# A change to a kernel

A Trainium2 kernel in Tile for eight cores. Each change is traced through the code before it is run; then its result is given, and at the end why.

## The inputs

From the reference program:

~~~python
kernel_name = 'mk_adj_preln_d2_adj_r2_7d0e90'
~~~

The reference program's inputs, by name, type and shape, before any split over the cores:

~~~text
x: bfloat16 [16, 512, 128]
adj: bfloat16 [512, 512]
L0_gnn_alpha_train: bfloat16 [512]
L0_gnn_w: bfloat16 [128, 128]
L0_gnn_d: bfloat16 [128]
L0_gnn_fc_in_w: bfloat16 [128, 128]
L0_gnn_fc_in_b: bfloat16 [128]
L1_gnn_Wc: bfloat16 [128, 128]
L1_gnn_bc: bfloat16 [128]
L1_gnn_g1: bfloat16 [128]
L1_gnn_be1: bfloat16 [128]
L1_gnn_Wq: bfloat16 [128, 128]
L1_gnn_Wk: bfloat16 [128, 128]
L1_gnn_Wv: bfloat16 [128, 128]
L1_gnn_Wo: bfloat16 [128, 128]
L1_gnn_bo: bfloat16 [128]
L1_gnn_g2: bfloat16 [128]
L1_gnn_be2: bfloat16 [128]
L1_gnn_W1: bfloat16 [128, 256]
L1_gnn_b1: bfloat16 [256]
L1_gnn_W2: bfloat16 [256, 128]
L1_gnn_b2: bfloat16 [128]
L1_gnn_g3: bfloat16 [128]
L1_gnn_be3: bfloat16 [128]
~~~

## The kernel

This version passes the check below.

~~~python
import contextlib
from math import comb
import concourse.bass as bass
from concourse import mybir
from concourse.replica_groups import get_cc_xor_peer_info
BF = mybir.dt.bfloat16
F = mybir.dt.float32
ALU = mybir.AluOpType
ACTF = mybir.ActivationFunctionType
AX = mybir.AxisListType
DT = 0.125
EPS = 1e-5
NEG = -30000.0
N_EIG = 6
def input_shard_spec():
    return {"x": (("core_a", "core_b", "hbm"), None, None)}
def kernel(tc, ins, outs):
    nc = tc.nc
    I = {k.replace("L0_gnn_", "a_").replace("L1_gnn_", ""): v for k, v in ins.items()}
    x_d, adj_d, out = I["x"], I["adj"], outs[0]
    V, S, G, P, SP = nc.vector, nc.scalar, nc.gpsimd, nc.tensor, nc.sync
    with (
        tc.sbuf_pool(name="cst", bufs=1) as cst,
        tc.sbuf_pool(name="wk", bufs=2) as wk,
        tc.psum_pool(name="ps", bufs=2) as ps,
        tc.psum_pool(name="pacc", bufs=1) as pacc,
        contextlib.ExitStack() as phase,
    ):
        phase.enter_context(tc.block(schedule_with_timeline_sim=True))
        def T(shape, dt=BF, name=None):
            return cst.tile(shape, dt, name=name)
        def W(shape, dt=BF, name=None, bufs=2):
            return wk.tile(shape, dt, name=name, bufs=bufs)
        def PS(shape, dt=F, tag="m"):
            return ps.tile(shape, dt, name=tag, tag=tag)
        def PX(shape, dt=F, tag="po"):
            return pacc.tile(shape, dt, name=tag, tag=tag)
        S.preload_act_table_set("natural_log_exp_and_others")
        pid = nc.partition_id()
        hi, lo2 = pid // 2, (pid % 2) * 2
        idn = T([128, 128], name="idn")
        G.memset(idn[:], 1.0)
        G.affine_select(out=idn[:], in_=idn[:], compare_op=ALU.is_equal, fill=0.0, base=0,
                        pattern=[[-1, 128]], channel_multiplier=1)
        xs = T([128, 2, 4, 128], name="xs")
        A = T([128, 4, 512], name="A")
        xv = x_d[:, :, :].rearrange("b (p t) d -> p b t d", t=4)
        av = adj_d[:, :].rearrange("(p t) m -> p t m", t=4)
        ac = T([128, 4], name="ac")
        w0 = T([128, 128], name="w0")
        colb = T([128, 10], name="colb")
        Wf = T([128, 128], name="Wf")
        def col(ap, i, n=1, eng=None):
            (eng or SP).dma_start(out=colb[:, i:i + n], in_=ap.rearrange("(k p) -> p k", p=128))
        SP.dma_start(out=A[:, 0:2], in_=av[:, 0:2])
        S.dma_start(out=A[:, 2:4], in_=av[:, 2:4])
        SP.dma_start(out=ac[:], in_=I["a_alpha_train"][:].rearrange("(p t) -> p t", t=4))
        S.dma_start(out=w0[:], in_=I["a_w"][:, :])
        col(I["a_d"][:], 0, eng=S)
        SP.dma_start(out=xs[:, 0], in_=xv[:, 0])
        SP.dma_start(out=xs[:, 1], in_=xv[:, 1])
        SP.dma_start(out=Wf[:], in_=I["a_fc_in_w"][:, :])
        col(I["a_fc_in_b"][:], 1)
        col(I["g1"][:], 2)
        col(I["be1"][:], 3)
        Wm = {}
        for n in ("Wc", "Wk", "Wq", "Wv", "Wo"):
            Wm[n] = T([128, 128], name=n)
            SP.dma_start(out=Wm[n][:], in_=I[n][:, :])
        rowt = T([128, 128], name="rowt")
        G.memset(rowt[:], 0.0)
        bro = T([128, 2, 128], name="bro")
        G.memset(bro[:], 0.0)
        col(I["g2"][:], 4)
        col(I["be2"][:], 5)
        col(I["b1"][:], 6, 2)
        SP.dma_start(out=bro[0:1, 0], in_=I["bc"][:].unsqueeze(0))
        SP.dma_start(out=bro[0:1, 1], in_=I["bo"][:].unsqueeze(0))
        SP.dma_start(out=rowt[0:1], in_=I["b2"][:].unsqueeze(0))
        SP.dma_start(out=rowt[1:2], in_=I["be2"][:].unsqueeze(0))
        W1 = T([128, 256], name="W1")
        SP.dma_start(out=W1[:], in_=I["W1"][:, :])
        W2 = T([128, 2, 128], name="W2")
        SP.dma_start(out=W2[:], in_=I["W2"][:, :].rearrange("(k p) d -> p k d", p=128))
        g3 = T([128, 128], name="g3")
        be3 = T([128, 128], name="be3")
        colf = T([128, 10], F, name="colf")
        warm = T([128, 512], name="warm")
        V.memset(warm[:], 0.0)
        nsel = T([128, 4, 128], name="nsel")
        V.memset(nsel[:], 0.0)
        ones = T([128, 128], name="ones")
        V.memset(ones[:], 1.0)
        epst = T([128, 1], F, name="epst")
        V.memset(epst[:], EPS)
        onef = T([128, 128], F, name="onef")
        V.memset(onef[:], 1.0)
        wps = PS([128, 512])
        for i in range(10):
            P.matmul(wps[:], lhsT=warm[:, 0:128], rhs=warm[:], start=True, stop=True)
        cc_ = T([128, 4], F, name="cc")
        V.tensor_scalar(cc_[:], ac[:], -1.0, 80.0, ALU.mult, ALU.min)
        S.activation(cc_[:], cc_[:], ACTF.Exp)
        V.tensor_scalar(cc_[:], cc_[:], 1.0, 2.0 / DT, ALU.add, ALU.mult)
        V.reciprocal(cc_[:], cc_[:])
        cch = T([128, 1], F, name="cch")
        V.tensor_copy(cch[:], cc_[:, bass.ds(hi, 1)])
        CIc = T([128, 128], name="CIc")
        V.tensor_scalar_mul(CIc[:], idn[:], cch[:, 0:1])
        nidn = T([128, 128], name="nidn")
        V.tensor_scalar_mul(nidn[:], idn[:], -1.0)
        V.tensor_copy(nsel[:, bass.ds(hi, 1), :], nidn[:].unsqueeze(1))
        CI = T([128, 4, 128], name="CI")
        for t in range(4):
            V.tensor_scalar_mul(CI[:, t], idn[:], cc_[:, t:t + 1])
        ccb = cc_[:].unsqueeze(2).to_broadcast([128, 4, 128])
        Av = A[:].rearrange("p t (q s) -> p t s q", s=4)
        Ah = T([128, 512], name="Ah")
        V.tensor_copy(Ah[:].unsqueeze(1), A[:, bass.ds(hi, 1), :])
        V.tensor_copy(colf[:, 0:1], colb[:, 0:1])
        dcl = T([128, 1], F, name="dcl")
        V.tensor_scalar(dcl[:], colf[:, 0:1], 0.0, 1.0, ALU.max, ALU.min)
        wp = PS([128, 128], BF)
        P.transpose(wp[:], w0[:], idn[:])
        wT = T([128, 128], name="wT")
        S.copy(wT[:], wp[:])
        wTd = T([128, 128], name="wTd")
        V.tensor_scalar(wTd[:], wT[:], dcl[:, 0:1], DT, ALU.mult, ALU.mult)
        R = T([128, 9, 128], name="R")
        G.tensor_copy(R[:, 0], idn[:])
        qp = PS([128, 128])
        P.matmul(qp[:], lhsT=wTd[:], rhs=wT[:], start=True, stop=True)
        V.scalar_tensor_tensor(R[:, 1], idn[:], 1.0 - DT, qp[:], ALU.mult, ALU.add)
        Ahv = Ah[:].rearrange("p (q s) -> p s q", s=4)
        p = PS([128, 4, 128], F, "s")
        for s in range(4):
            P.matmul(p[:, s], lhsT=Ahv[:, s], rhs=CIc[:], start=True, stop=False)
            P.matmul(p[:, s], lhsT=nsel[:, s], rhs=CIc[:], start=False, stop=True)
        for i in range(7):
            P.matmul(wps[:], lhsT=warm[:, 0:128], rhs=warm[:], start=True, stop=True)
        d_ = T([128, 4, 128], name="d1")
        V.tensor_tensor(d_[:], p[:], ccb, ALU.mult)
        P2g = T([128, 8, 2, 128], name="P2g")
        P3g = T([128, 8, 2, 128], name="P3g")
        hh = []
        for i in range(2):
            p = PS([128, 4, 128], F, "s")
            for m in range(4):
                for k in range(4):
                    P.matmul(p[:, m], lhsT=Av[:, k, m], rhs=d_[:, k], start=k == 0, stop=False)
                P.matmul(p[:, m], lhsT=nidn[:], rhs=d_[:, m], start=False, stop=True)
            h = T([128, 2, 128], name=f"Ph{i}")
            S.copy(h[:], p[:, bass.ds(lo2, 2), :])
            hh.append(h)
            if i == 0:
                d_ = T([128, 4, 128], name="d2")
                V.tensor_tensor(d_[:], p[:], ccb, ALU.mult)
        with tc.collective(replica_groups=[list(range(8))], shared_outs=[P2g[:], P3g[:]], sems=2) as cc:
            for i, (g, h) in enumerate(((P2g, hh[0]), (P3g, hh[1]))):
                cc.remote_dma_broadcast_einops(g[:].rearrange("p r s c -> p r (s c)"), h[:].rearrange("p s c -> p (s c)"),
                                               remote_sem=cc.sems[i], repeat="R p f -> S p R f")
            for i, g in enumerate((P2g, P3g)):
                cc.wait_inc(cc.sems[i], 16, acquire=[g[:]])
        def gt(g, s, n):
            return g[:, 2 * n + s // 2, s % 2]
        def gr(g, s):
            return g[:].rearrange("p (n h) s c -> p n h s c", h=2)[:, :, s // 2, s % 2]
        for a, lo, n in ((1, 1, 1), (2, 1, 2), (4, 1, 4)):
            p = PS([128, n, 128])
            P.matmul(p[:], lhsT=R[:, a], rhs=R[:, lo:lo + n], start=True, stop=True)
            V.tensor_copy(R[:, a + 1:a + 1 + n], p[:])
        AT = T([128, 4, 4, 128], name="AT")
        S2 = T([128, 4, 4, 128], name="S2")
        MB = T([128, 4, 512], name="MB")
        for s in range(4):
            p = PX([128, 4, 128], BF, "psm" if s % 2 else "po")
            for t in range(4):
                P.transpose(p[:, t], Av[:, t, s], idn[:])
            S.copy(AT[:, s], p[:])
            (V if s % 2 else G).tensor_tensor(S2[:, s], AT[:, s], Av[:, s], ALU.add)
        v = W([128, 4], name="v")
        V.memset(v[:], 1.0)
        irho = T([128, 1], F, name="irho")
        for it in range(N_EIG + 1):
            p = PX([128, 4])
            for j in range(4):
                for i in range(4):
                    P.matmul(p[:, j:j + 1], lhsT=S2[:, i, j], rhs=v[:, i:i + 1], start=i == 0, stop=i == 3)
            if it == N_EIG:
                break
            if it == 0:
                y = T([128, 4], F, name="y0")
                V.tensor_copy(y[:], p[:])
                tot = PX([128, 4])
                P.matmul(tot[:], lhsT=onef[:], rhs=y[:], start=True, stop=True)
                rt = T([128, 1], F, name="rtot")
                V.tensor_reduce(rt[:], tot[:], AX.X, ALU.add)
                V.tensor_scalar_mul(rt[:], rt[:], 1.0 / 512.0)
                V.reciprocal(irho[:], rt[:])
                p = y
            v = W([128, 4], name="v")
            V.tensor_scalar_mul(v[:], p[:], irho[:, 0:1])
        qd = T([128, 2, 4], F, name="qd")
        V.tensor_tensor(qd[:, 0], p[:], v[:], ALU.mult)
        V.tensor_tensor(qd[:, 1], v[:], v[:], ALU.mult)
        qs = T([128, 2], F, name="qs")
        V.tensor_reduce(qs[:], qd[:], AX.X, ALU.add)
        lp = PX([128, 2])
        P.matmul(lp[:], lhsT=onef[:], rhs=qs[:], start=True, stop=True)
        ld = T([128, 2], F, name="ld")
        V.tensor_copy(ld[:], lp[:])
        den = T([128, 1], F, name="den")
        V.scalar_tensor_tensor(den[:], ld[:, 1:2], 2e-8, ld[:, 0:1], ALU.mult, ALU.add)
        V.reciprocal(den[:], den[:])
        lam2 = T([128, 1], F, name="lam2")
        V.scalar_tensor_tensor(lam2[:], ld[:, 1:2], 4.0, den[:], ALU.mult, ALU.mult)
        def stats(src, mv, t0=0):
            st = W([128, 4, 6], F, name="st")
            for t in range(4):
                V.bn_stats(st[:, t], src[:, t])
            for t in range(4):
                V.bn_aggr(mv[:, t0 + t], st[:, t])
        def rstd_act(mv, n):
            ve = W([128, n], F, name=f"ve{n}")
            S.activation(ve[:], mv[:, :, 1], ACTF.Ln, bias=epst[:, 0:1])
            y = W([128, n], F, name=f"rs{n}", bufs=4)
            S.activation(y[:], ve[:], ACTF.Exp, scale=-0.5)
            return y
        def transpose4(src, tag):
            p = PS([128, 4, 128], BF, tag)
            for t in range(4):
                P.transpose(p[:, t], src[:, t], idn[:])
            return p
        mv8 = T([128, 8, 2], F, name="mv8")
        for b in range(2):
            stats(xs[:, b], mv8, 4 * b)
        rs8 = rstd_act(mv8, 8)
        nm8 = T([128, 4], F, name="nm8")
        V.scalar_tensor_tensor(nm8[:], mv8[:, 4:8, 0], -1.0, rs8[:, 4:8], ALU.mult, ALU.mult)
        x0 = []
        x0T = []
        for b in range(2):
            o = W([128, 4, 128], name="x0n")
            for t in range(4):
                j = 4 * b + t
                if b == 0:
                    V.tensor_scalar(o[:, t], xs[:, b, t], mv8[:, j, 0:1], rs8[:, j:j + 1], ALU.subtract, ALU.mult)
                else:
                    S.activation(o[:, t], xs[:, b, t], ACTF.Relu, scale=rs8[:, j:j + 1], bias=nm8[:, t:t + 1])
            if b == 0:
                V.tensor_scalar_max(o[:], o[:], 0.0)
            x0.append(o)
            tp = transpose4(o, "m")
            xt = W([128, 4, 128], name="x0T")
            (S.copy if b == 0 else V.tensor_copy)(xt[:], tp[:])
            x0T.append(xt)
        PT = T([128, 4, 4, 128], name="PT")
        for s2 in range(2):
            p = PS([128, 2, 4, 128], F, "s")
            for i in range(2):
                s = 2 * s2 + i
                for t in range(4):
                    P.matmul(p[:, i, t], lhsT=Av[:, t, s], rhs=CI[:, t], start=True, stop=t != s)
                    if t == s:
                        P.matmul(p[:, i, t], lhsT=nidn[:], rhs=CI[:, t], start=False, stop=True)
            S.copy(PT[:, 2 * s2:2 * s2 + 2], p[:])
        sid = {}
        for c in (1, 7, 6, 5, 15, 4, 10, 20, 3, 35, 2, 21):
            sid[c] = T([128, 128], name=f"sid{c}")
            V.tensor_scalar_mul(sid[c][:], idn[:], DT * c)
        sWf = {1: Wf}
        for c in (8, 28, 56, 70):
            sWf[c] = T([128, 128], name=f"sWf{c}")
            V.tensor_scalar_mul(sWf[c][:], Wf[:], float(c))
        Gm = T([128, 9, 128], name="Gm")
        for grp in ((6, 7, 8), (3, 4, 5), (0, 1, 2)):
            p = PS([128, 3, 128])
            for i, j in enumerate(grp):
                P.matmul(p[:, i], lhsT=sWf[comb(8, j)][:], rhs=R[:, 8 - j], start=True, stop=j > 7)
                for k in range(0, 8 - j):
                    P.matmul(p[:, i], lhsT=sid[comb(j + k, j)][:], rhs=R[:, k], start=False, stop=k == 7 - j)
            S.copy(Gm[:, grp[0]:grp[0] + 3], p[:])
        UT = T([128, 4, 128], name="UT")
        Bm = T([128, 128], name="Bm")
        def bias_chain():
            V.tensor_copy(colf[:, 1:2], colb[:, 1:2])
            U = T([128, 4, 9], name="U")
            V.memset(U[:, :, 0], 1.0)
            for j in range(2):
                p = PX([128, 4], F, "psm")
                for n in range(4):
                    for m in range(4):
                        P.matmul(p[:, n:n + 1], lhsT=PT[:, m, n], rhs=U[:, m, j:j + 1], start=m == 0, stop=m == 3)
                V.tensor_copy(U[:, :, j + 1], p[:])
            for j in range(2):
                p = PX([128, 4, 3], F, "psm")
                for n in range(4):
                    for m in range(4):
                        P.matmul(p[:, n], lhsT=gt(P3g, m, n), rhs=U[:, m, 3 * j:3 * j + 3], start=m == 0, stop=m == 3)
                V.tensor_copy(U[:, :, 3 * j + 3:3 * j + 6], p[:])
            G.memset(UT[:], 0.0)
            p = PX([9, 4, 128], BF, "psm")
            for n in range(4):
                P.transpose(p[:, n], U[:, n], idn[:])
            V.tensor_copy(UT[0:9], p[:])
            bz = T([128, 9, 9], name="bz")
            G.memset(bz[:], 0.0)
            for j in range(9):
                G.tensor_scalar_mul(bz[:, j, j:j + 1], colf[:, 1:2], float(comb(8, j)))
            G.memset(Bm[:], 0.0)
            p = PX([9, 128], F, "psm")
            for j in range(9):
                P.matmul(p[:], lhsT=bz[:, j], rhs=R[:, 8 - j], start=j == 0, stop=j == 8)
            V.tensor_copy(Bm[0:9], p[:])
        r = [None, None]
        xr = [None, None]
        VT = [[x0T[b]] for b in range(2)]
        TAG = ("s", "m")
        def baby(b, src, nm):
            p = PS([128, 4, 128], F, TAG[b])
            for s in range(4):
                P.matmul(p[:], lhsT=x0[b][:, s], rhs=src(s), start=s == 0, stop=s == 3)
            t_ = W([128, 4, 128], name=nm)
            S.copy(t_[:], p[:])
            VT[b].append(t_)
        def stage(b, i):
            p = PS([128, 4, 128], F, TAG[b])
            for t in range(4):
                for k in range(3):
                    P.matmul(p[:, t], lhsT=VT[b][k][:, t], rhs=Gm[:, 3 * i + k], start=k == 0, stop=i == 2 and k == 2)
                if i == 0:
                    P.matmul(p[:, t], lhsT=UT[:, t], rhs=Bm[:], start=False, stop=False)
                    P.matmul(p[:, t], lhsT=idn[:], rhs=xs[:, b, t], start=False, stop=False)
                if i < 2:
                    for s in range(4):
                        P.matmul(p[:, t], lhsT=gt(P3g, s, t), rhs=r[b][:, s], start=False, stop=s == 3)
            if i > 0:
                r[b] = W([128, 4, 128], name=f"r{b}")
                (V.tensor_copy if b else S.copy)(r[b][:], p[:])
            else:
                xr[b] = p
        def l0(b):
            baby(b, lambda s: PT[:, s], "V1T")
            baby(b, lambda s: gr(P2g, s), "V2T")
            stage(b, 2)
            if b == 0:
                bias_chain()
            stage(b, 1)
            stage(b, 0)
        V.tensor_copy(colf[:, 2:8], colb[:, 2:8])
        SP.dma_start(out=g3[:], in_=I["g3"][:].partition_broadcast(128))
        SP.dma_start(out=be3[:], in_=I["be3"][:].partition_broadcast(128))
        Cm = T([128, 128], name="Cm")
        V.tensor_scalar_add(Cm[:], idn[:], -1.0 / 128.0)
        onesD = T([128, 128], name="onesD")
        G.memset(onesD[:], 1.0 / 128.0)
        blk = T([128, 128], name="blk")
        G.memset(blk[:], 0.0)
        for h in range(4):
            G.memset(blk[32 * h:32 * h + 32, 32 * h:32 * h + 32], 1.0)
        zer = T([128, 128], name="zer")
        G.memset(zer[:], 0.0)
        idf = T([128, 128], F, name="idf")
        G.tensor_copy(idf[:], idn[:])
        self_ = T([128, 4, 128], F, name="self")
        G.memset(self_[:], 0.0)
        for h in range(4):
            G.memset(self_[32 * h:32 * h + 1, h], 1.0)
        pw = T([128, 1], F, name="pw")
        G.memset(pw[:], -0.5)
        eps3 = T([128, 1], F, name="eps3")
        V.memset(eps3[:], EPS)
        tiny = T([128, 1], F, name="tiny")
        V.memset(tiny[:], 1e-37)
        def centre(w_ap, nm, k=1):
            m = T([128, k], F, name=nm + "_m")
            V.tensor_reduce(m[:], w_ap, AX.X, ALU.add)
            V.tensor_scalar_mul(m[:], m[:], 1.0 / 128.0)
            o = T([128, k, 128], name=nm + "_c")
            for i in range(k):
                V.tensor_scalar(o[:, i], w_ap[:, i], m[:, i:i + 1], None, ALU.subtract)
            return o
        Wcc = centre(Wm["Wc"][:].unsqueeze(1), "Wc")
        Woc = centre(Wm["Wo"][:].unsqueeze(1), "Wo")
        W2c = centre(W2[:], "W2", 2)
        broc = centre(bro[:], "bro", 2)
        ones4 = T([128, 512], name="ones4")
        G.memset(ones4[:], 1.0)
        r2c = centre(rowt[:].unsqueeze(1), "rw")
        rows4 = T([128, 4, 128], name="rows4")
        G.tensor_copy(rows4[:], r2c[:].to_broadcast([128, 4, 128]))
        W1g = T([128, 256], name="W1g")
        V.tensor_scalar_mul(W1g[:], W1[:], colf[:, 4:5])
        D2 = T([128, 128], name="D2")
        V.tensor_scalar_mul(D2[:], Cm[:], colf[:, 4:5])
        g3b = g3[:].unsqueeze(1)
        rowsg = T([128, 4, 128], name="rowsg")
        G.tensor_tensor(rowsg[:], rows4[:], g3b.to_broadcast([128, 4, 128]), ALU.mult)
        W2g = T([128, 2, 128], name="W2g")
        G.tensor_tensor(W2g[:], W2c[:], g3b.to_broadcast([128, 2, 128]), ALU.mult)
        D2g = T([128, 128], name="D2g")
        G.tensor_tensor(D2g[:], D2[:], g3[:], ALU.mult)
        bvec = T([128, 2], F, name="bvec")
        p = PX([128, 2], F, "psm")
        for k in range(2):
            P.matmul(p[:, k:k + 1], lhsT=W1[:, k * 128:(k + 1) * 128], rhs=colb[:, 5:6], start=True, stop=True)
        V.tensor_tensor(bvec[:], p[:], colf[:, 6:8], ALU.add)
        SCL = 1.0 / (32.0 ** 0.5)
        LIM = 80.0 / SCL
        xb3 = [None, None]
        last_exp = [None]
        fl = [None]
        def fill(n, src):
            for _ in range(n if fl[0] is not None else 0):
                P.matmul(fl[0][:], lhsT=zer[:], rhs=src, start=True, stop=True)
        def t_rstd(yT, nm, tag, after=None, act_sq=False):
            sq = W([128, 512], name="sq")
            if act_sq:
                S.activation(sq[:], yT[:], ACTF.Square)
            else:
                yb = W([128, 512], name="yb")
                V.tensor_copy(yb[:], yT[:])
                V.tensor_tensor(sq[:], yb[:], yb[:], ALU.mult)
            vp = PS([128, 512], F, tag)
            P.matmul(vp[:], lhsT=onesD[:], rhs=sq[:], start=True, stop=True)
            fill(6, sq[:])
            lg = W([128, 512], F, name="lg")
            ln = S.activation(lg[:], vp[:], ACTF.Ln, bias=eps3[:, 0:1])
            if after is not None:
                tc.add_manual_dep(ln.ins, after.ins.name, NOSYNC, reason="one table switch")
            last_exp[0] = S.activation(lg[:], lg[:], ACTF.Exp, scale=-0.5)
            o = W([128, 4, 128], name=nm)
            V.tensor_tensor(o[:].rearrange("p a b -> p (a b)"), yT[:], lg[:], ALU.mult)
            fill(3, o[:].rearrange("p a b -> p (a b)"))
            return o
        def l1_pre(b, tag):
            fl[0] = PX([128, 512]) if b == 0 else None
            mv = W([128, 4, 2], F, name="mv", bufs=4)
            stats(xr[b], mv)
            xc = W([128, 2, 128], F, name="xc")
            if b == 0:
                for t in (0, 1):
                    V.tensor_scalar(xc[:, t], xr[b][:, t], mv[:, t, 0:1], 0.0, ALU.subtract, ALU.max)
            rs = rstd_act(mv, 4)
            nm = W([128, 4], F, name="nm")
            if b == 0:
                V.scalar_tensor_tensor(nm[:], mv[:, :, 0], -1.0, rs[:], ALU.mult, ALU.mult)
            else:
                G.tensor_tensor(nm[:], mv[:, :, 0], rs[:], ALU.mult)
                G.tensor_scalar_mul(nm[:], nm[:], -1.0)
            xh = W([128, 4, 128], name="xh")
            for t in ((2, 3) if b == 0 else range(4)):
                S.activation(xh[:, t], xr[b][:, t], ACTF.Relu, scale=rs[:, t:t + 1], bias=nm[:, t:t + 1])
            if b == 0:
                for t in (0, 1):
                    V.tensor_scalar_mul(xh[:, t], xc[:, t], rs[:, t:t + 1])
            tp = transpose4(xh, tag)
            xhT = W([128, 4, 128], name="xhT")
            S.copy(xhT[:], tp[:])
            p = PS([128, 4, 128], F, tag)
            for s in range(4):
                P.matmul(p[:], lhsT=xh[:, s], rhs=AT[:, s], start=s == 0, stop=s == 3)
            xb3[b] = W([128, 4, 128], F, name="xb3")
            V.tensor_tensor(xb3[b][:], xr[b][:], be3[:].unsqueeze(1).to_broadcast([128, 4, 128]), ALU.add)
            xpT = W([128, 4, 128], name="xpT")
            V.scalar_tensor_tensor(xpT[:], p[:], lam2[:, 0:1], xhT[:], ALU.mult, ALU.subtract)
            z = PS([128, 512], F, tag)
            P.matmul(z[:], lhsT=broc[:, 0], rhs=ones4[:], start=True, stop=False)
            P.matmul(z[:], lhsT=Wcc[:, 0], rhs=xpT[:], start=False, stop=True)
            zn = t_rstd(z, "zn", tag, act_sq=True)
            x1T = W([128, 4, 128], name="x1T")
            hT = W([128, 4, 128], name="hT")
            S.activation(hT[:], zn[:], ACTF.Relu, scale=colf[:, 2:3], bias=colf[:, 3:4])
            fill(3, hT[:])
            V.tensor_tensor(x1T[:], hT[:], xhT[:], ALU.add)
            qT = W([128, 512], name="qT")
            kT = W([128, 512], name="kT")
            p = PS([128, 512], F, tag)
            P.matmul(p[:], lhsT=Wm["Wq"][:], rhs=x1T[:], start=True, stop=True)
            S.copy(qT[:], p[:])
            p = PS([128, 512], F, tag)
            P.matmul(p[:], lhsT=Wm["Wk"][:], rhs=x1T[:], start=True, stop=True)
            V.tensor_copy(kT[:], p[:])
            sqq = W([128, 2, 512], name="sqq")
            V.tensor_tensor(sqq[:, 0], qT[:], qT[:], ALU.mult)
            V.tensor_tensor(sqq[:, 1], kT[:], kT[:], ALU.mult)
            p = PS([128, 512], F, tag)
            for i in range(2):
                P.matmul(p[:], lhsT=blk[:], rhs=sqq[:, i], start=i == 0, stop=i == 1)
            fill(3, sqq[:, 1])
            mx = W([128, 1], F, name="mx")
            V.tensor_reduce(mx[:], p[:], AX.X, ALU.max)
            safe = W([128, 1], F, name="safe")
            V.tensor_single_scalar(safe[:], mx[:], LIM, ALU.is_le)
            qg = W([128, 512], name="qg")
            V.tensor_scalar_mul(qg[:], qT[:], safe[:, 0:1])
            vv = W([128, 4, 128], name="vv")
            p = PS([128, 4, 128], F, tag)
            for t in range(4):
                P.matmul(p[:, t], lhsT=x1T[:, t], rhs=Wm["Wv"][:], start=True, stop=True)
            S.copy(vv[:], p[:])
            return dict(x1T=x1T, qT=qT, kT=kT, qg=qg, vv=vv, safe=safe)
        def attn(b, c):
            qg, kT, vv = c["qg"], c["kT"], c["vv"]
            po = PX([128, 512], F, "po")
            psm = PX([128, 512], F, "psm")
            Ep = None
            for i in range(7 * b):
                P.matmul(psm[:], lhsT=zer[:], rhs=qg[:], start=i == 0, stop=False)
            for mt in range(4):
                E = W([128, 4, 512], name="E", bufs=3)
                sp = [PS([128, 2, 512], F, "s") for _ in range(2)]
                for h in range(4):
                    P.matmul(sp[h // 2][:, h % 2], lhsT=kT[32 * h:32 * h + 32, mt * 128:(mt + 1) * 128],
                             rhs=qg[32 * h:32 * h + 32, :], start=True, stop=True, tile_position=(32 * h, 0))
                if Ep is not None and mt < 3:
                    for h in range(3 if b == 0 else 1):
                        P.matmul(po[:], lhsT=zer[:], rhs=Ep[:, h], start=False, stop=False)
                Ep = E
                for hp in range(2):
                    last_exp[0] = S.activation(E[:, 2 * hp:2 * hp + 2], sp[hp][:], ACTF.Exp, scale=SCL)
                    V.tensor_tensor(E[:, 2 * hp:2 * hp + 2], E[:, 2 * hp:2 * hp + 2],
                                    MB[:, mt].unsqueeze(1).to_broadcast([128, 2, 512]), ALU.mult)
                for h in range(4):
                    P.matmul(po[32 * h:32 * h + 32, :], lhsT=vv[:, mt, 32 * h:32 * h + 32], rhs=E[:, h],
                             start=mt == 0, stop=mt == 3, tile_position=(0, 32 * h))
                for h in range(4):
                    P.matmul(psm[32 * h:32 * h + 32, :], lhsT=ones[:, 0:32], rhs=E[:, h],
                             start=mt == 0 and b == 0, stop=mt == 3, tile_position=(0, 32 * h))
            rc = W([128, 512], F, name="rc")
            S.activation(rc[:], psm[:], ACTF.Ln, bias=tiny[:, 0:1])
            last_exp[0] = S.activation(rc[:], rc[:], ACTF.Exp, scale=-1.0)
            V.tensor_tensor(c["oT"][:], po[:], rc[:], ALU.mult)
        def exact_attn(b, c):
            def masked(mask):
                mk = W([128, 512], F, name="mk")
                V.tensor_single_scalar(mk[:], mask, 0.0, ALU.is_gt)
                ng = W([128, 512], F, name="ng")
                V.tensor_scalar(ng[:], mk[:], -1.0, 1e9, ALU.add, ALU.mult)
                def one(p):
                    sm = W([128, 512], F, name="sm")
                    V.scalar_tensor_tensor(sm[:], p, SCL, mk[:], ALU.mult, ALU.mult)
                    V.tensor_tensor(sm[:], sm[:], ng[:], ALU.add)
                    return sm
                return one
            def heads(lhs, rhs, i):
                sp = [PS([128, 2, 512], F, "s") for _ in range(2)]
                for h in range(4):
                    P.matmul(sp[h // 2][:, h % 2], lhsT=lhs[32 * h:32 * h + 32, i * 128:(i + 1) * 128],
                             rhs=rhs[32 * h:32 * h + 32, :], start=True, stop=True, tile_position=(32 * h, 0))
                return [sp[h // 2][:, h % 2] for h in range(4)]
            Mx = W([128, 4, 128], F, name="Mx", bufs=1)
            V.memset(Mx[:], 0.0)
            for nt in range(4):
                mk = W([128, 4, 128], name="mkn")
                V.tensor_copy(mk[:], Av[:, nt])
                one = masked(mk[:].rearrange("p a b -> p (a b)"))
                for h, p in enumerate(heads(c["qT"], c["kT"], nt)):
                    V.tensor_reduce(Mx[:, nt, 32 * h:32 * h + 1], one(p)[:], AX.X, ALU.max)
            p = PS([128, 4, 128], F, "m")
            for nt in range(4):
                P.matmul(p[:, nt], lhsT=Mx[:, nt], rhs=idf[:], start=True, stop=True)
            RM = W([128, 512], F, name="RM", bufs=1)
            V.tensor_copy(RM[:], p[:].rearrange("p a b -> p (a b)"))
            MX = W([128, 4, 512], F, name="MX", bufs=1)
            for h in range(4):
                p = PS([128, 512], F, "m")
                P.matmul(p[:], lhsT=self_[:, h], rhs=RM[:], start=True, stop=True)
                V.tensor_copy(MX[:, h], p[:])
            po = PX([128, 512], F, "po")
            psm = PX([128, 512], F, "psm")
            for mt in range(4):
                one = masked(MB[:, mt])
                for h, p in enumerate(heads(c["kT"], c["qT"], mt)):
                    sm = one(p)
                    V.tensor_tensor(sm[:], sm[:], MX[:, h], ALU.subtract)
                    e = W([128, 512], name="ee")
                    last_exp[0] = S.activation(e[:], sm[:], ACTF.Exp)
                    for o_, l in ((po, c["vv"][:, mt, 32 * h:32 * h + 32]), (psm, ones[:, 0:32])):
                        P.matmul(o_[32 * h:32 * h + 32, :], lhsT=l, rhs=e[:], start=mt == 0, stop=mt == 3,
                                 tile_position=(0, 32 * h))
            rc = W([128, 512], F, name="rc")
            V.reciprocal(rc[:], psm[:])
            V.tensor_tensor(c["oT"][:], po[:], rc[:], ALU.mult)
        def mid(b, c, tag, after=None):
            y = PS([128, 512], F, tag)
            P.matmul(y[:], lhsT=broc[:, 1], rhs=ones4[:], start=True, stop=False)
            P.matmul(y[:], lhsT=Cm[:], rhs=c["x1T"][:], start=False, stop=False)
            P.matmul(y[:], lhsT=Woc[:, 0], rhs=c["oT"][:], start=False, stop=True)
            return t_rstd(y, "x2T", tag, after, after is None)
        def ffn(b, x2T, tag, after):
            mT = W([128, 2, 4, 128], name="mT")
            for k in range(2):
                p = PS([128, 4, 128], F, tag)
                P.matmul(p[:], lhsT=W1g[:, k * 128:(k + 1) * 128], rhs=x2T[:], start=True, stop=True)
                ge = S.activation(mT[:, k], p[:], ACTF.Gelu, bias=bvec[:, k:k + 1])
                tc.add_manual_dep(ge.ins, after.ins.name, NOSYNC, reason="one table switch")
            return mT, ge
        NOSYNC = mybir.DependencyInfo(mybir.DependencyClass.NoSync, mybir.DependencyReason.DATA)
        def table(name, after):
            t = S.preload_act_table_set(name)
            tc.add_manual_dep(t.ins, after.ins.name, NOSYNC, reason="one table switch")
            return t
        def tail(b, x2T, mT, o, tag, after=None):
            if tag == "s":
                yy = PS([128, 2, 4, 128], F, "s")
                y = [yy[:, 0, 0:2], yy[:, 1, 0:2]]
                yg = PS([128, 4, 128], F, "s")
            else:
                y = [PS([128, 2, 128], F, "m")[:] for _ in range(2)]
                yg = PX([128, 4, 128], F, "po")
            for hf in range(2):
                P.matmul(y[hf], lhsT=ones[:], rhs=rows4[:, 0:2], start=True, stop=False)
                for t in range(2):
                    P.matmul(y[hf][:, t], lhsT=x2T[:, 2 * hf + t], rhs=D2[:], start=False, stop=False)
            for k in range(2):
                for t in (2, 0, 3, 1):
                    P.matmul(y[t // 2][:, t % 2], lhsT=mT[:, k, t], rhs=W2c[:, k], start=False, stop=k == 1 and t % 2 == 1)
            P.matmul(yg[:], lhsT=ones[:], rhs=rowsg[:], start=True, stop=False)
            for t in range(4):
                P.matmul(yg[:, t], lhsT=x2T[:, t], rhs=D2g[:], start=False, stop=False)
            for t in range(4):
                for k in range(2):
                    P.matmul(yg[:, t], lhsT=mT[:, k, t], rhs=W2g[:, k], start=False, stop=k == 1 and t == 3)
            mv = W([128, 4, 2], F, name="mv", bufs=4)
            st = W([128, 2, 6], F, name="st2")
            jk = W([128, 2, 128], name="jk")
            for t in range(2):
                S.activation(jk[:, t], y[1][:, t], ACTF.Square, scale=128.0 ** -0.5, accum_out=mv[:, 2 + t, 1:2])
                V.bn_stats(st[:, t], y[0][:, t])
            for t in range(2):
                V.bn_aggr(mv[:, t], st[:, t])
            ve = W([128, 4], F, name="vet")
            rs = W([128, 4], F, name="rst")
            if after is None:
                G.tensor_scalar_add(ve[:], mv[:, :, 1], EPS)
                G.tensor_tensor(rs[:], ve[:], pw[:, 0:1].to_broadcast([128, 4]), ALU.pow)
            else:
                l = S.activation(ve[:], mv[:, :, 1], ACTF.Ln, bias=eps3[:, 0:1])
                tc.add_manual_dep(l.ins, after.ins.name, NOSYNC, reason="one table switch")
                S.activation(rs[:], ve[:], ACTF.Exp, scale=-0.5)
            for t in range(4):
                V.scalar_tensor_tensor(o[:, t], yg[:, t], rs[:, t:t + 1], xb3[b][:, t], ALU.mult, ALU.add)
        gath = [T([128, 8, 512], name=f"gath{b}") for b in range(2)]
        for b in range(2):
            G.memset(gath[b][:], 0.0)
        rmx = T([128, 4, 256], name="rmx")
        V.tensor_tensor(rmx[:], A[:, :, 0:256], A[:, :, 256:512], ALU.max)
        V.tensor_tensor(rmx[:, :, 0:128], rmx[:, :, 0:128], rmx[:, :, 128:256], ALU.max)
        V.tensor_tensor(rmx[:, :, 0:64], rmx[:, :, 0:64], rmx[:, :, 64:128], ALU.max)
        V.tensor_tensor(rmx[:, :, 0:32], rmx[:, :, 0:32], rmx[:, :, 32:64], ALU.max)
        V.tensor_tensor(rmx[:, :, 0:16], rmx[:, :, 0:16], rmx[:, :, 16:32], ALU.max)
        rm4 = T([128, 4], F, name="rm4")
        V.tensor_reduce(rm4[:], rmx[:, :, 0:16], AX.X, ALU.max)
        dmin = T([128, 1], F, name="dmin")
        V.tensor_reduce(dmin[:], rm4[:], AX.X, ALU.min)
        l0(0)
        C = [l1_pre(0, "s")]
        l0(1)
        for s in range(4):
            V.tensor_single_scalar(MB[:, s], AT[:, s].rearrange("p a b -> p (a b)"), 0.0, ALU.is_gt)
        C.append(l1_pre(1, "m"))
        ov = out[:, :, :].rearrange("(r b) (p t) d -> b p r (t d)", b=2, t=4)
        for b in range(2):
            C[b]["oT"] = W([128, 512], name="oT")
            C[b]["o"] = W([128, 4, 128], name="o")
        u = T([128, 1], F, name="u")
        V.tensor_tensor(u[:], C[0]["safe"][:], C[1]["safe"][:], ALU.mult)
        V.tensor_scalar(dmin[:], dmin[:], 0.0, None, ALU.is_gt)
        V.tensor_tensor(u[:], u[:], dmin[:], ALU.mult)
        p = PS([128, 1], F, "m")
        P.matmul(p[:], lhsT=onef[:], rhs=u[:], start=True, stop=True)
        ui = T([128, 1], mybir.dt.int32, name="ui")
        V.tensor_single_scalar(ui[:], p[:], 127.5, ALU.is_gt)
        attn(0, C[0])
        x2a = mid(0, C[0], "m")
        attn(1, C[1])
        def tail_slow(b, x2T, mT, o, after):
            y = PS([128, 4, 128], F, "m")
            P.matmul(y[:], lhsT=ones[:], rhs=rows4[:], start=True, stop=False)
            for t in range(4):
                P.matmul(y[:, t], lhsT=x2T[:, t], rhs=D2[:], start=False, stop=False)
                for k in range(2):
                    P.matmul(y[:, t], lhsT=mT[:, k, t], rhs=W2c[:, k], start=False, stop=k == 1 and t == 3)
            mv = W([128, 4, 2], F, name="mv", bufs=4)
            stats(y, mv)
            ve = W([128, 4], F, name="vet")
            l = S.activation(ve[:], mv[:, :, 1], ACTF.Ln, bias=eps3[:, 0:1])
            tc.add_manual_dep(l.ins, after.ins.name, NOSYNC, reason="one table switch")
            rs = W([128, 4], F, name="rst")
            S.activation(rs[:], ve[:], ACTF.Exp, scale=-0.5)
            fg = W([128, 4, 128], F, name="fg", bufs=1)
            for t in range(4):
                V.scalar_tensor_tensor(fg[:, t], y[:, t], rs[:, t:t + 1], g3[:], ALU.mult, ALU.mult)
            V.tensor_tensor(o[:], fg[:], xb3[b][:], ALU.add)
        gt_ = table("gelu_and_others", last_exp[0])
        m0, ge = ffn(0, x2a, "m", gt_)
        x2b = mid(1, C[1], "s", table("natural_log_exp_and_others", ge))
        m1, _ = ffn(1, x2b, "s", table("gelu_and_others", last_exp[0]))
        tail(0, x2a, m0, C[0]["o"], "m")
        ok = nc.values_load(ui[0:1, 0:1], engines=[mybir.EngineType.PE, mybir.EngineType.Activation, mybir.EngineType.DVE],
                            min_val=0, max_val=1)
        def fallback(b):
            with tc.If(ok == 0):
                exact_attn(b, C[b])
                x2 = mid(b, C[b], "m")
                m, ge = ffn(b, x2, "m", last_exp[0])
                tail_slow(b, x2, m, C[b]["o"], table("natural_log_exp_and_others", ge))
        def deliver(cc, b):
            for arm in tc.SwitchCoreId([mybir.EngineType.Pool]):
                rank = arm.logical % 8
                if rank:
                    to = get_cc_xor_peer_info(arm.logical, rank, node_id_4=arm.node_id_4)
                    cc.remote_dma(gath[b][:, rank], C[b]["o"][:].rearrange("p t d -> p (t d)"), remote_sem=cc.sems[b],
                                  pid=to.peer_pid, routing_id=to.peer_routing_id, dma_engine_mask=to.peer_dma_mask)
                else:
                    if b == 0:
                        cc.wait_entry_barrier(synchronizes=[g[:] for g in gath])
                    inc = 0
                    for r in range(1, 8):
                        fr = get_cc_xor_peer_info(arm.logical + r, r, node_id_4=arm.node_id_4)
                        inc += bin(fr.peer_dma_mask).count("1")
                    cc.wait_inc(cc.sems[b], inc, acquire=[gath[b][:]])
            SP.dma_start(out=ov[b][:, 0], in_=C[b]["o"][:].rearrange("p t d -> p (t d)"))
            SP.dma_start(out=ov[b][:, 1:8], in_=gath[b][:, 1:8])
        phase.close()
        fallback(0)
        with tc.collective(replica_groups=[list(range(8))], shared_outs=[g[:] for g in gath], sems=2) as cc:
            deliver(cc, 0)
            with tc.block(schedule_with_timeline_sim=True):
                tail(1, x2b, m1, C[1]["o"], "s", S.preload_act_table_set("natural_log_exp_and_others"))
            fallback(1)
            deliver(cc, 1)
~~~

## The check

Each version is built for the chip and then run in the instruction-level simulator with its race detector on. The run must end, and the outputs must be finite and agree with the reference within bounds. A version can fail by a data race, a semaphore race, a deadlock, NaN or inf, wrong values, a read of memory that it has not written, or a refusal by the build. The simulator fills memory that was never written with NaN and refuses most reads of bytes that still belong to an earlier tile. Tile gives a tile its slot at its first write; tiles of one tag take their slots in the order in which the code first writes them, while other ready work may be reordered; a deadlock over slots is found when the kernel is built.

## Change 1, to the kernel above

~~~diff
--- before.py
+++ after.py
@@ -601,7 +601,7 @@
             t = S.preload_act_table_set(name)
             tc.add_manual_dep(t.ins, after.ins.name, NOSYNC, reason="one table switch")
             return t
-        def tail(b, x2T, mT, o, tag, after=None):
+        def tail_a(b, x2T, tag):
             if tag == "s":
                 yy = PS([128, 2, 4, 128], F, "s")
                 y = [yy[:, 0, 0:2], yy[:, 1, 0:2]]
@@ -613,22 +613,29 @@
                 P.matmul(y[hf], lhsT=ones[:], rhs=rows4[:, 0:2], start=True, stop=False)
                 for t in range(2):
                     P.matmul(y[hf][:, t], lhsT=x2T[:, 2 * hf + t], rhs=D2[:], start=False, stop=False)
+            P.matmul(yg[:], lhsT=ones[:], rhs=rowsg[:], start=True, stop=False)
+            for t in range(4):
+                P.matmul(yg[:, t], lhsT=x2T[:, t], rhs=D2g[:], start=False, stop=False)
+            return y, yg
+        def tail(b, yy, mT, o, after=None):
+            y, yg = yy
             for k in range(2):
                 for t in (2, 0, 3, 1):
                     P.matmul(y[t // 2][:, t % 2], lhsT=mT[:, k, t], rhs=W2c[:, k], start=False, stop=k == 1 and t % 2 == 1)
-            P.matmul(yg[:], lhsT=ones[:], rhs=rowsg[:], start=True, stop=False)
-            for t in range(4):
-                P.matmul(yg[:, t], lhsT=x2T[:, t], rhs=D2g[:], start=False, stop=False)
-            for t in range(4):
-                for k in range(2):
+            for k in range(2):
+                for t in range(4):
                     P.matmul(yg[:, t], lhsT=mT[:, k, t], rhs=W2g[:, k], start=False, stop=k == 1 and t == 3)
             mv = W([128, 4, 2], F, name="mv", bufs=4)
-            st = W([128, 2, 6], F, name="st2")
+            st = W([128, 4, 6], F, name="st2")
             jk = W([128, 2, 128], name="jk")
+            act = after is not None
             for t in range(2):
-                S.activation(jk[:, t], y[1][:, t], ACTF.Square, scale=128.0 ** -0.5, accum_out=mv[:, 2 + t, 1:2])
+                if act:
+                    S.activation(jk[:, t], y[1][:, t], ACTF.Square, scale=128.0 ** -0.5, accum_out=mv[:, 2 + t, 1:2])
+                else:
+                    V.bn_stats(st[:, 2 + t], y[1][:, t])
                 V.bn_stats(st[:, t], y[0][:, t])
-            for t in range(2):
+            for t in range(2 if act else 4):
                 V.bn_aggr(mv[:, t], st[:, t])
             ve = W([128, 4], F, name="vet")
             rs = W([128, 4], F, name="rst")
@@ -697,7 +704,8 @@
         m0, ge = ffn(0, x2a, "m", gt_)
         x2b = mid(1, C[1], "s", table("natural_log_exp_and_others", ge))
         m1, _ = ffn(1, x2b, "s", table("gelu_and_others", last_exp[0]))
-        tail(0, x2a, m0, C[0]["o"], "m")
+        tail(0, tail_a(0, x2a, "m"), m0, C[0]["o"])
+        ya1 = tail_a(1, x2b, "s")
         ok = nc.values_load(ui[0:1, 0:1], engines=[mybir.EngineType.PE, mybir.EngineType.Activation, mybir.EngineType.DVE],
                             min_val=0, max_val=1)
         def fallback(b):
@@ -728,6 +736,6 @@
         with tc.collective(replica_groups=[list(range(8))], shared_outs=[g[:] for g in gath], sems=2) as cc:
             deliver(cc, 0)
             with tc.block(schedule_with_timeline_sim=True):
-                tail(1, x2b, m1, C[1]["o"], "s", S.preload_act_table_set("natural_log_exp_and_others"))
+                tail(1, ya1, m1, C[1]["o"], S.preload_act_table_set("natural_log_exp_and_others"))
             fallback(1)
             deliver(cc, 1)
~~~

### Trace

1. The diff, hunk by hunk.
 - `tail` is split. `tail_a(b, x2T, tag)` creates `y` and `yg` and issues the opening matmuls (`ones` × `rows4`, `x2T` × `D2`, `ones` × `rowsg`, `x2T` × `D2g`). PSUM tags touched: `s`, or `m` plus `po`.
 - The new `tail(b, yy, mT, o, after)` issues the `mT` matmuls into those tiles. The `yg` loop becomes k outer, t inner. `st` grows from [128, 2, 6] to [128, 4, 6] under tag `st2`. With `after is None`, `y[1]` goes through `V.bn_stats`/`V.bn_aggr` instead of the ScalarE Square.
 - Call site in the first block: `tail(0, tail_a(0, x2a, "m"), ...)`, then `ya1 = tail_a(1, x2b, "s")` before `values_load`.
 - Call site in the collective: `tail(1, ya1, m1, ...)`, with no tag.

2. Accumulation flags in the split, b = 1. `yy` is [128, 2, 4, 128] fp32, so `yy[:, 0, 0:2]` starts at byte 0 and `yy[:, 1, 0:2]` at byte 2048: two different banks. Each bank gets one `start=True` matmul of 256 columns, then `start=False` ones. `yg` is another tile, with one `start=True` over 512 columns. Does the later half of a group lose its bits? The Trainium skill's PSUM page says only a `first_mm` matmul in the same bank and quadrant clears them, and VectorE or ScalarE writes do not. As long as the slots belong to `yy` and `yg`, the sums hold. Whether they are allowed to hold the slots that long is a separate question, taken in step 6.

3. Reordered `yg` loop. For k = 0, t = 0..3 add into four column slices; for k = 1 the same, with `stop` at k = 1, t = 3, the last matmul issued. Each slice receives the same eight-matmul total as before. `y[t // 2]` gets its `stop` at k = 1 for t = 3 and t = 1. In the order (2, 0, 3, 1) these are the last writes into `y[1]` and `y[0]`. Closed by `stop=k == 1 and t % 2 == 1`.

4. Statistics for b = 0. `after` is None, so `act` is False. Trip t = 0 writes `st[:, 2]` from `y[1][:, 0]` and `st[:, 0]` from `y[0][:, 0]`; t = 1 writes `st[:, 3]` and `st[:, 1]`. Then `for t in range(4)` aggregates `mv[:, 0..3]`, and `G.tensor_scalar_add(ve[:], mv[:, :, 1], EPS)` reads column 1, written for all four. GpSimd reads SBUF here, not PSUM. VectorE reads one PSUM input per instruction. For b = 1, `act` is True: `mv[:, 2:4, 1]` comes from `accum_out` and `mv[:, 0:2]` from `bn_aggr`; `st[:, 2:4]` is never written, but is never read either. Is the variance the same quantity? The rows are centred (`rows4` from `r2c`, `D2` from `Cm`, `W2c`), so mean square and variance agree up to rounding. `st2` grows by 48 bytes per buffer, which is small.

5. Tile use for b = 0. `tail_a(0, x2a, "m")` takes two `m` tiles and a `po` tile, and `tail(0, ...)` follows at once in program order. The earlier `po` (from `attn(1)`) is last read by `V.tensor_tensor(c["oT"][:], po[:], rc[:], ALU.mult)`, written before. The `m` tiles of `ffn(0)` are read by the Gelu, also earlier. All readers that free these slots precede the new tiles, and the new tiles' own readers come before any later `m` or `po` tile. This closes.

6. Tile use for b = 1. `ps` has `bufs=2`, so tag `s` has two slots, each the size of the largest tile, [128, 2, 512] fp32, 4096 bytes, two banks. `tail_a(1, x2b, "s")` first writes `yy` (slot X) and `yg` (slot Y), after the two `s` tiles of `ffn(1)` are released by their Gelu reads. Both slots are then occupied. The last users of `yy` and `yg` are in `tail(1, ya1, ...)`: the `mT` matmuls, the Square and `bn_stats` reads, and `V.scalar_tensor_tensor(o[:, t], yg[:, t], ...)`. So neither slot is free until after that call.

7. What is written under tag `s` between the two? In program order: `ok = nc.values_load`, the definitions, `phase.close()`, `fallback(0)`, the collective, `deliver(cc, 0)`, `tail(1, ...)`. `fallback(0)` traces its body under `with tc.If(ok == 0)`, and `exact_attn(0, C[0])` calls `heads(c["qT"], c["kT"], nt)`, which does `sp = [PS([128, 2, 512], F, "s") for _ in range(2)]`. First trip, nt = 0: `P.matmul(sp[0][:, 0], ...)` is the first write of a new `s` tile and needs a slot. X belongs to `yy` and Y to `yg`. The count is two slots, two live tiles, a third requested.

8. Could the third tile get space elsewhere? Banks: `m` 2 × 1, `s` 2 × 2, `po` 1, `psm` 1, total 8 of 8, and a tag only uses its own slots. Could the scheduler run `tail(1)` ahead of `fallback(0)`? The `If` is one discrete unit, and `phase.close()` ends the first block before it. `tail(1)` sits in a later `tc.block` inside the collective, after `deliver(cc, 0)`. That delivery reads `C[0]["o"]`, which `fallback(0)` writes through `tail_slow`. `tail(1)` also first writes tiles of the tags `mv`, `vet` and `rst` after `tail_slow` in `fallback(0)` does, and its last reads of `yy` and `yg` go with those tiles, so the release of `yy` and `yg` lies behind the `If`, and the `If` waits for that release: a cycle.

9. Does it matter that the branch is not taken when `ok` is 1? Slot assignment is done when the kernel is built, and the body of the `If` is traced whatever the runtime value. The request for an `s` slot in `heads` therefore exists in every build. In the earlier ordering, `tail` created its `s` tiles only after `fallback(0)`, so nothing under `s` was live across the branch.

10. Remaining places. `fallback(1)` follows `tail(1)`, so its `s` tiles would find free slots. Semaphores and the `deliver` code are untouched. `ya1` is defined before it is read. `x2b` is now last read earlier than before, which does not lengthen its life.

11. Weighing: the arithmetic, flags and statistics of the split hold. The PSUM slots do not: `yy` and `yg` keep both `s` slots across `fallback(0)`, whose `heads` needs two of them before the code that would free them. This is independent of schedule and data, so the forecast is a slot deadlock found when the kernel is built.

Verdict before the run: it deadlocks (chance of passing: 3 in 100).

### Result

The version deadlocked.

~~~text
concourse.bass_interp.DeadlockException: Deadlock detected!
Tile s_1541 (needed by I-1532, BassTileConditionalBlock from kernel.py::712) is waiting for a slot of tag 's' (without tag= or offset=, a tile's tag is its name) of pool 'ps' (bufs=2); all of that tag's slots are held by s_1507, s_1508.
If the tiles on a line above must be live at the same time, raise bufs= for their tag or give some of them another tag.
Core 0, ins I-1897, BassTileSwitchBlock from kernel.py::718 deadlocked waiting for instruction I-1894, InstTensorTensor from kernel.py::702 to complete in instruction I-1897
Core 0, ins I-2474, InstDMACopy from kernel.py::732 deadlocked waiting for instruction I-1894, InstTensorTensor from kernel.py::702 to complete in instruction I-2474
Core 0, ins I-2475, InstDMACopy from kernel.py::733 deadlocked waiting for instruction I-2313, InstRemoteWaitInc from kernel.py::731 to complete in instruction I-2475
Core 0, ins I-2475, InstDMACopy from kernel.py::733 deadlocked waiting for instruction I-2162, InstRemoteWaitInc from kernel.py::731 to complete in instruction I-2475
Core 0, ins I-2475, InstDMACopy from kernels/tile_own_fc5b9867f1
~~~

## Trying a fix

Steps 6 to 8 found it: s_1507 and s_1508 fit `yy` and `yg` of `ya1`, and s_1541 a tile of `heads` inside `fallback(0)`. All eight banks belong to tags that the fallback uses, so the opening matmuls must follow it, while still preceding `deliver(cc, 0)`.

~~~diff
--- before.py
+++ after.py
@@ -706,5 +706,4 @@
         m1, _ = ffn(1, x2b, "s", table("gelu_and_others", last_exp[0]))
         tail(0, tail_a(0, x2a, "m"), m0, C[0]["o"])
-        ya1 = tail_a(1, x2b, "s")
         ok = nc.values_load(ui[0:1, 0:1], engines=[mybir.EngineType.PE, mybir.EngineType.Activation, mybir.EngineType.DVE],
                             min_val=0, max_val=1)
@@ -734,4 +733,5 @@
         phase.close()
         fallback(0)
+        ya1 = tail_a(1, x2b, "s")
         with tc.collective(replica_groups=[list(range(8))], shared_outs=[g[:] for g in gath], sems=2) as cc:
             deliver(cc, 0)
~~~

The `s` readers of `fallback(0)` now precede `yy` and `yg`. Until `tail(1, ya1, ...)` releases them, only `deliver(cc, 0)` intervenes, and it takes no PSUM; `fallback(1)` follows. The fallback creates one `x2T` and one `mT`, which can take the slots of `x2a` and `m0`, leaving `x2b` and `m1`. The main new risk is that the matmuls stand between two scheduling blocks, a small one. The changed statistics, hidden until now, read only written columns. Chance of passing: 91 in 100.

The patched version passed the check.

The run confirms that the slot cycle is gone and that the split, the `yg` order and the statistics together pass; no hunk was tested alone, and nothing ran on a chip. The patch cures the fault. It gives up starting `ya1` in the first block, ahead of `fallback(0)`. "must follow it" is too strong: `heads` is another place to mend, for instance with one-bank `m` tiles taken singly.

## Why change 1 failed

The deciding rule comes from the message: one slot per live tile of a tag, so a tile held across a conditional block leaves one slot of its tag fewer for the tiles in its body, and `heads` has two `s` tiles live at once. Before the change, `tail(1, ...)` created its `s` tiles only after `fallback(0)`, so none was live there. The patched version restores that order while the opening matmuls keep their own function.

On a chip. The build stops while the instructions are being ordered, so no program exists and nothing reaches a chip.

The trace in hindsight. The forecast of a slot deadlock was right, by the right cause; steps 6 to 8 decided it. The bank sum of step 8 recounts to 8: two for `m`, four for `s`, one each for `po` and `psm`.

One count in step 3 is false: each `yg` slice does not receive eight matmuls. The k and t loop issues eight in all, two per slice, or four per slice with the two opening ones; the order and the `stop` placement still hold. Step 2's "only" also leaves out the PE transpose of 1- or 2-byte elements, which the same page says clears a bank's bits too; no transpose writes `yy` or `yg`, so its conclusion stands.

The failing run bears out steps 8 and 9: `tail(1)` did not free the slots ahead of the conditional block, whose body claims its slots when the kernel is built. The flags, sums and statistics of steps 2 to 4 first ran in the patched version, which keeps those lines and agrees with the reference within bounds.

To carry over. When a split makes tiles live across a conditional block, add to them the most tiles of their tag that the block's body has live at once, whether the branch is taken or not: if the sum is above the tag's slots, they do not fit together. Then find whether the code that frees the held tiles comes after the block.
